# A change to a kernel

A Trainium2 kernel in Tile. Each change is traced through the code before it is run; then its result is given, and at the end why.

## The inputs

The reference program's inputs, by name, type and shape:

~~~text
x: float32 [3125, 256]
src: int32 [53125]
dst: int32 [53125]
edge_type_16: int32 [53125]
edge_weight: float32 [53125]
L0_gnn_thetas: float32 [3, 256, 256]
L0_gnn_phis: float32 [3, 256, 256]
L0_gnn_gammas: float32 [3, 256]
L0_gnn_betas: float32 [3, 256]
L1_gnn_basis1: float32 [8, 256, 256]
L1_gnn_att1: float32 [16, 8]
L1_gnn_root1: float32 [256, 256]
L1_gnn_bias1: float32 [256]
L1_gnn_ln1_g: float32 [256]
L1_gnn_ln1_b: float32 [256]
L1_gnn_basis2: float32 [8, 256, 256]
L1_gnn_att2: float32 [16, 8]
L1_gnn_root2: float32 [256, 256]
L1_gnn_bias2: float32 [256]
L1_gnn_ln2_g: float32 [256]
L1_gnn_ln2_b: float32 [256]
L2_gnn_W: float32 [256, 256]
L2_gnn_b: float32 [256]
L3_gnn_Wqkv: float32 [256, 768]
L3_gnn_bqkv: float32 [768]
L3_gnn_ln_attn_g: float32 [256]
L3_gnn_ln_attn_b: float32 [256]
L3_gnn_ln_res_g: float32 [256]
L3_gnn_ln_res_b: float32 [256]
L3_gnn_W_in: float32 [256, 1024]
L3_gnn_b_in: float32 [1024]
L3_gnn_W_out: float32 [1024, 256]
L3_gnn_b_out: float32 [256]
~~~

## The kernel

This version passes the check below. Parts that the changes do not touch are left out, as marked.

~~~python
from contextlib import ExitStack
import numpy as np
import concourse.bass as bass
import concourse.tile as tile
from concourse import mybir
from concourse._compat import with_exitstack
F32 = mybir.dt.float32
BF = mybir.dt.bfloat16
I32 = mybir.dt.int32
AF = mybir.ActivationFunctionType
OP = mybir.AluOpType
AX = mybir.AxisListType
PSUM = bass.MemoryType.PSUM
DRAM = bass.MemoryType.DRAM
N = 3125
E = 53125
D = 256
T = 25
KS = [42, 24, 22, 21, 20, 20, 19, 18, 18, 17, 17, 17, 16, 16, 15, 15, 14, 14, 14, 13, 13, 12, 11, 10, 9]
NRS = [128] * 24 + [53]
SO = [sum(KS[:j]) for j in range(T)]
S = sum(KS)
EP, EC = 125, 425
PADF = 48
EPS = 1e-5
KP = [k + 1 for k in KS]
def windows(kp, nr):
    nch = -(-nr * kp // 128)
    win = []
    for c in range(nch):
        n0 = 128 * c // kp
        n1 = min((128 * c + 127) // kp, nr - 1)
        win.append((n0, n1))
    return win
WIN = [windows(KP[j], NRS[j]) for j in range(T)]
NCH = [len(w) for w in WIN]
WID = [max(b - a + 1 for a, b in w) for w in WIN]
CO = [sum(NCH[:j]) for j in range(T)]
SC = sum(NCH)
# ... lines 40 to 44 left out
MTOT = _o
def emask_np():
    m = np.zeros((128, MTOT), np.float32)
    for j in range(T):
        kp, o, w = KP[j], MOFF[(KP[j], NRS[j])], WID[j]
        for c, (n0, n1) in enumerate(WIN[j]):
            for e in range(128):
                n = (128 * c + e) // kp
                if n <= n1:
                    m[e, o + c * w + n - n0] = 1.0
    return m
def extra():
    return {"emask": emask_np()}
ORD3 = [22, 0] + list(range(1, 22)) + [23, 24]
def bc(t, free, off=0, parts=None):
    a = t if isinstance(t, bass.AP) else t[:]
    p = list(a.ap[0])
    if parts is not None:
        p = [p[0], parts]
    return bass.AP(tensor=a.tensor, offset=a.offset + off, ap=[p] + [list(f) for f in free])
class Kern:
    def __init__(self, tc, ins, out, stop=None):
        self.tc, self.nc, self.i, self.out, self.stop = tc, tc.nc, ins, out, stop
        self.done = False
    def gather(self, out, table, idx, axis=0):
        self.nc.gpsimd.indirect_dma_start(
            out=out, out_offset=None, in_=table,
            in_offset=bass.IndirectOffsetOnAxis(ap=idx, axis=axis))
    def run(self):
        with ExitStack() as ctx:
            self.top(ctx)
    def top(self, ctx):
        tc, nc = self.tc, self.nc
        self.cst = ctx.enter_context(tc.tile_pool(name="cst", bufs=1))
        self.dr = ctx.enter_context(tc.tile_pool(name="dr", bufs=1, space=DRAM))
        self.constants()
        self.pos = self.cst.tile([128, S], I32, name="pos_nm")
        self.mask = self.cst.tile([128, S], F32, name="mask_nm")
        self.nperm = self.cst.tile([128, T], I32, name="nperm")
        self.nf = self.cst.tile([128, T], F32, name="nf")
        self.key = self.cst.tile([128, T], F32, name="keyp")
        self.flg = self.cst.tile([128, 2 * T + 5], F32, name="flg")
        nc.vector.memset(self.flg, 0.0)
        self.idxb = self.cst.tile([128, T], I32, name="idxb")
        self.etab = self.dr.tile([(2 * PADF + E) * 3], F32, name="etab")
        self.tabs = [self.dr.tile([T * 128, 257 if l == 0 else 256], F32, name=f"ptab{l}") for l in range(3)]
        self.x1t = self.dr.tile([T * 128, 256], F32, name="x1t")
        self.h1t = self.dr.tile([T * 128, 256], F32, name="h1t")
        self.yt = self.dr.tile([T * 128, 256], F32, name="yt")
        self.qvt = self.dr.tile([T * 128, 512], F32, name="qvt")
        self.kt = self.dr.tile([T * 128, 256], F32, name="kt")
        self.fl = [self.dr.tile([3, 128 * KP[j]], F32, name=f"fl{j}") for j in range(T)]
        self.xpc = ExitStack()
        xpp = self.xpc.enter_context(tc.tile_pool(name="xpp", bufs=1, side="right"))
        self.xp = [xpp.tile([128, D], F32, name=f"xp{j}") for j in range(T)]
        with ExitStack() as c0:
            self.xT = c0.enter_context(tc.tile_pool(name="xTp", bufs=1, side="right")).tile([128, 2, T * 128], F32, name="xT")
            with ExitStack() as c1:
# ... lines 103 to 105 left out
                ep = c0.enter_context(tc.tile_pool(name="em", bufs=1, side="right"))
                self.coef = ep.tile([128, SC, 16], F32, name="coef")
                self.emi = ep.tile([128, SC], I32, name="emi")
# ... lines 109 to 123 left out
        bad = self.cst.tile([1, 1], I32, name="bad")
        with tc.tile_pool(name="fin", bufs=1) as fp, tc.tile_pool(name="finp", bufs=1, space=PSUM) as fpp:
            fs = fp.tile([128, 1], F32, name="fs")
            nc.vector.tensor_reduce(fs, self.flg, AX.X, OP.add)
            ps = fpp.tile([1, 1], F32, name="fps")
# ... lines 129 to 134 left out
    def dump(self, tiles, key):
        if self.stop != key:
            return False
        for j in range(T):
            nr = NRS[j]
            self.scatter(tiles[j][:nr], j)
        self.done = True
        return True
    def scatter(self, src, j):
        nr = NRS[j]
        self.nc.gpsimd.indirect_dma_start(
            out=self.out, out_offset=bass.IndirectOffsetOnAxis(ap=self.nperm[:nr, j:j + 1], axis=0),
            in_=src, in_offset=None)
    def constants(self):
        nc, cst = self.nc, self.cst
        it = cst.tile([128, 128], I32, name="it_pf")
        nc.gpsimd.iota(it, pattern=[[1, 128]], base=0, channel_multiplier=-1)
        self.ident = cst.tile([128, 128], F32, name="ident")
        nc.vector.tensor_scalar(self.ident, it, 0.0, None, OP.is_equal)
        self.uincl = cst.tile([128, 128], F32, name="uincl")
        nc.vector.tensor_scalar(self.uincl, it, 0.0, None, OP.is_ge)
        self.ustr = cst.tile([128, 128], F32, name="ustr")
        nc.vector.tensor_scalar(self.ustr, it, 0.0, None, OP.is_gt)
        self.ltstr = cst.tile([64, 64], F32, name="ltstr")
        nc.vector.tensor_scalar(self.ltstr, it[:64, :64], 0.0, None, OP.is_lt)
        self.sh64 = cst.tile([64, 128], F32, name="sh64")
        nc.vector.tensor_scalar(self.sh64, it[:64, :], 64.0, None, OP.is_equal)
        self.ones = cst.tile([128, 128], F32, name="ones")
        nc.vector.memset(self.ones, 1.0)
        self.ioc = cst.tile([128, 128], F32, name="ioc")
        nc.gpsimd.iota(self.ioc, pattern=[[1, 128]], base=0, channel_multiplier=0,
                       allow_small_or_imprecise_dtypes=True)
        self.iocb = cst.tile([128, 128], BF, name="iocb")
        nc.vector.tensor_copy(self.iocb, self.ioc)
        self.iop = cst.tile([128, 1], F32, name="iop")
        nc.gpsimd.iota(self.iop, pattern=[[0, 1]], base=0, channel_multiplier=1,
                       allow_small_or_imprecise_dtypes=True)
        self.kcb = cst.tile([128, T], F32, name="kcb")
        for j in range(T):
            nc.vector.memset(self.kcb[:, j:j + 1], float((PADF - KS[j] - 1) * 3))
        self.real = cst.tile([128, T], F32, name="real")
        nc.vector.memset(self.real, 1.0)
        nc.vector.tensor_scalar(self.real[:, T - 1:T], self.iop, 53.0, None, OP.is_lt)
    def wL0(self, ctx):
        nc, tc = self.nc, self.tc
        wp = ctx.enter_context(tc.tile_pool(name="w0", bufs=1))
        self.w0 = [wp.tile([128, 2, 512], F32, name=f"w0_{l}") for l in range(3)]
        self.gam = wp.tile([128, 3, 2], F32, name="gam")
        self.bet = wp.tile([128, 3, 2], F32, name="bet")
# ... lines 184 to 186 left out
        with tc.tile_pool(name="w0l", bufs=2) as lp, tc.tile_pool(name="w0p", bufs=2, space=PSUM) as pp:
            for l in range(3):
                th = lp.tile([128, 2, 256], F32, name="th")
                ph = lp.tile([128, 2, 256], F32, name="ph")
# ... lines 191 to 193 left out
                for s, w in enumerate((th, ph)):
                    ps = pp.tile([128, 2, 256], F32, name="wps")
# ... lines 196 to 199 left out
    def pre(self, ctx):
        nc, tc = self.nc, self.tc
        p = ctx.enter_context(tc.tile_pool(name="pre", bufs=1))
        pp = ctx.enter_context(tc.tile_pool(name="prep", bufs=2, space=PSUM))
        p2 = ctx.enter_context(tc.tile_pool(name="prep2", bufs=2, space=PSUM))
        dsti = p.tile([EP, EC + 1], I32, name="dsti")
        nc.vector.memset(dsti[:, EC:EC + 1], -1)
        nc.sync.dma_start(dsti[:, :EC], self.i["dst"].rearrange("(p c) -> p c", p=EP))
        raw = p.tile([EP, 3, EC], I32, name="raw")
# ... lines 209 to 212 left out
        for c in range(T):
            nc.scalar.dma_start(self.xp[c][:NRS[c]], xi[c * 128:c * 128 + NRS[c]])
        lo_i = p.tile([EP, EC + 1], I32, name="lo_i")
        lob = p.tile([EP, EC + 1], BF, name="lob")
        hib = p.tile([EP, EC + 1], BF, name="hib")
# ... lines 218 to 222 left out
        hp = hctx.enter_context(tc.tile_pool(name="hist", bufs=1))
        ohl = hp.tile([EP, 64, EC + 1], BF, name="ohl")
        ohh = hp.tile([EP, 49, EC + 1], BF, name="ohh")
# ... lines 226 to 229 left out
        tabi = p.tile([EP, EC, 3], F32, name="tabi")
# ... lines 231 to 233 left out
        zt = p.tile([1, PADF * 3], F32, name="zt")
# ... lines 235 to 239 left out
        for c in range(T):
            nr = NRS[c]
            tp = p2.tile([128, 2, 128], F32, name="tp")
            for k in range(2):
                nc.tensor.transpose(tp[:, k, :nr], self.xp[c][:nr, k * 128:(k + 1) * 128], self.ident[:nr, :nr])
            nc.scalar.copy(xTo[:, :, c * 128:c * 128 + nr], tp[:, :, :nr])
        cps = pp.tile([64, 49], F32, name="cps", tag="sm")
        for c in range(EC):
            nc.tensor.matmul(cps, ohl[:, :, c], ohh[:, :, c], start=(c == 0), stop=(c == EC - 1))
        c64 = p.tile([64, 49], F32, name="c64")
        nc.vector.tensor_copy(c64, cps)
        hctx.close()
        pl = ctx.enter_context(tc.tile_pool(name="prel", bufs=1))
        pt = pl.tile([128, T, 257], F32, name="pt")
        for c in range(T):
            nr = NRS[c]
            pq = p2.tile([128, 256], F32, name="pq")
            for k in range(2):
                nc.tensor.matmul(pq[:nr], xTo[:, k, c * 128:c * 128 + nr], self.w0[0][:, k, :256], start=(k == 0), stop=(k == 1))
            nc.scalar.copy(pt[:nr, c, :256], pq[:nr])
        cp = pp.tile([128, T], F32, name="cp", tag="sm")
        nc.tensor.matmul(cp, self.ident[:64, :], bc(c64, [[2, 25]]), start=True, stop=False)
        nc.tensor.matmul(cp[:, :24], self.sh64, bc(c64, [[2, 24]], off=1), start=False, stop=True)
        cnt = p.tile([128, T], F32, name="cnt")
        nc.vector.tensor_copy(cnt, cp)
        cum = p.tile([128, T], F32, name="cum")
# ... lines 266 to 268 left out
        ep = pp.tile([128, T], F32, name="ep", tag="sm")
        nc.tensor.matmul(ep, self.uincl, cnt, start=True, stop=False)
        nc.tensor.matmul(ep, self.ones, cum, start=False, stop=True)
        epi = p.tile([128, T], I32, name="epi")
        nc.vector.tensor_copy(epi, ep)
        pay = p.tile([128, T, 5], BF, name="pay")
        e0 = p.tile([128, T], I32, name="e0")
# ... lines 276 to 281 left out
        kb = p.tile([128, T], F32, name="kb")
# ... lines 283 to 285 left out
        oh = pl.tile([128, T, 64], BF, name="ohk")
        nc.vector.tensor_tensor(oh, bc(pay, [[5, T], [0, 64]], off=2), bc(self.iocb, [[0, T], [1, 64]]), OP.is_equal)
        ce = p.tile([128, T + 1, 64], BF, name="ce")
# ... lines 289 to 291 left out
        rr = p.tile([128, 64], F32, name="rr")
        nc.vector.tensor_copy(rr, ce[:, T])
        tk = pp.tile([64, 1], F32, name="tk", tag="sm")
        nc.tensor.matmul(tk, rr, self.ones[:, 0:1], start=True, stop=True)
        tb = p.tile([64, 128], F32, name="tb")
        nc.vector.tensor_copy(tb, bc(tk, [[0, 128]]))
        bp = pp.tile([128, 64], F32, name="bp", tag="sm")
        nc.tensor.matmul(bp, self.ustr, rr, start=True, stop=False)
        nc.tensor.matmul(bp, tb, self.ltstr, start=False, stop=True)
        b_s = p.tile([128, 64], F32, name="b_s")
        nc.vector.tensor_copy(b_s, bp)
        w = p.tile([128, T, 64], F32, name="w")
        nc.vector.tensor_tensor(w, ce[:, :T], bc(b_s, [[0, T], [1, 64]]), OP.add)
        nc.vector.tensor_tensor(w, w, oh, OP.mult)
        posf = p.tile([128, T], F32, name="posf")
        nc.vector.tensor_reduce(posf, w, AX.X, OP.add)
        nc.vector.tensor_copy(pt[:, :, 256], posf)
        posi = p.tile([128, T], I32, name="posi")
        nc.vector.tensor_copy(posi, posf)
        pli = p.tile([128, T], I32, name="pli")
        plo = p.tile([128, T], F32, name="plo")
        phb = p.tile([128, T], BF, name="phb")
        nc.vector.tensor_scalar(pli, posi, 127, None, OP.bitwise_and)
        nc.vector.tensor_copy(plo, pli)
        phi_ = p.tile([128, T], I32, name="phi")
        nc.vector.tensor_scalar(phi_, posi, 7, None, OP.arith_shift_right)
        nc.vector.tensor_copy(phb, phi_)
        ohj = p.tile([128, T, T], BF, name="ohj")
        nc.vector.tensor_tensor(ohj, bc(phb, [[1, T], [0, T]]), bc(self.iocb, [[0, T], [1, T]]), OP.is_equal)
        mvp = p.tile([128, T, 5, T], BF, name="mvp")
        nc.vector.tensor_tensor(mvp, bc(ohj, [[T, T], [0, 5], [1, T]]), bc(pay, [[5, T], [1, 5], [0, T]]), OP.mult)
        ohr = p.tile([128, T, 128], BF, name="ohr")
        ip = pp.tile([128, 5, T], F32, name="ip", tag="sm")
# ... lines 325 to 327 left out
        ip_s = p.tile([128, 5, T], F32, name="ip_s")
        nc.vector.tensor_copy(ip_s, ip)
        ef = p.tile([128, T], F32, name="ef")
# ... lines 331 to 339 left out
    def spawn(self, gen):
        self.pend.append(gen)
    def tick(self, n=1):
        for _ in range(n):
            for g in list(self.pend):
                try:
                    next(g)
                except StopIteration:
                    self.pend.remove(g)
    def drain(self):
        while self.pend:
            self.tick()
    def L0(self, ctx):
        nc, tc = self.nc, self.tc
        bp = ctx.enter_context(tc.tile_pool(name="l0b", bufs=3))
        gp = ctx.enter_context(tc.tile_pool(name="l0g", bufs=9))
        wk = ctx.enter_context(tc.tile_pool(name="l0w", bufs=2))
        st = ctx.enter_context(tc.tile_pool(name="l0s", bufs=1))
        pq_ = ctx.enter_context(tc.tile_pool(name="l0pq", bufs=2, space=PSUM))
        tp_ = ctx.enter_context(tc.tile_pool(name="l0tp", bufs=2, space=PSUM))
        pp_ = ctx.enter_context(tc.tile_pool(name="l0pp", bufs=3, space=PSUM))
        ep = ctx.enter_context(tc.tile_pool(name="emp", bufs=2))
        eps_ = ctx.enter_context(tc.tile_pool(name="emps", bufs=1, space=PSUM))
        self.pend = []
        blks, sels, fls = {}, {}, {}
        att = st.tile([16, 16], F32, name="att")
        nc.scalar.dma_start(att[:, :8], self.i["L1_gnn_att1"])
        nc.scalar.dma_start(att[:, 8:], self.i["L1_gnn_att2"])
        is15 = st.tile([16, 1], F32, name="is15")
        nc.vector.tensor_scalar(is15, self.iop[:16], 15.0, None, OP.is_equal)
        def checks():
            f = self.flg
            kc = st.tile([128, T], F32, name="kc")
            nc.vector.scalar_tensor_tensor(kc, self.key, 3.0, self.kcb, OP.mult, OP.add)
            nc.vector.tensor_scalar(f[:, T:2 * T], kc, float(3 * PADF), None, OP.is_gt)
            with tc.tile_pool(name="chk", bufs=1) as cp:
                sd = cp.tile([EP, 3, EC], I32, name="c_sd")
# ... lines 377 to 381 left out
                t = cp.tile([EP, EC], F32, name="c_t")
                nc.vector.tensor_tensor(t, sd[:, 2], sd[:, 1], OP.is_lt)
                nc.vector.tensor_reduce(f[:EP, 2 * T:2 * T + 1], t, AX.X, OP.add)
                a = cp.tile([EP, 2, EC], I32, name="c_a")
                q = cp.tile([EP, 2, EC], I32, name="c_q")
                g = cp.tile([EP, 2, EC], I32, name="c_g")
                w = cp.tile([EP, 2, EC], F32, name="c_w")
                v = t
                r = cp.tile([EP, 4], F32, name="c_r")
                ri = cp.tile([EP, 2, 4], I32, name="c_ri")
                rf = cp.tile([EP, 8], F32, name="c_rf")
# ... lines 393 to 408 left out
                ps = tp_.tile([128, 2, 128], F32, name="tp")
# ... lines 410 to 413 left out
        def fetch(j):
            K, nr = KS[j], NRS[j]
            blk = bp.tile([128, KS[0] + 1, 3], F32, name="blk")
            tot = (2 * PADF + E) * 3
# ... lines 418 to 422 left out
            d = bp.tile([128, KS[0]], F32, name="dsel")
            sel = bp.tile([128, KS[0]], I32, name="sel")
# ... lines 425 to 427 left out
        def fetch2(j):
            K, nr, blk = KS[j], NRS[j], blks[j]
            nc.vector.tensor_tensor(self.flg[:nr, j:j + 1], blk[:nr, K:K + 1, 0], self.nf[:nr, j:j + 1], OP.not_equal)
            fl = bp.tile([128, 3, KP[0]], F32, name="fl")
            if nr < 128:
                nc.vector.memset(fl, 0.0)
            nc.vector.tensor_scalar(fl[:nr, 0, K:K + 1], self.iop[:nr], float(128 * j), None, OP.add)
            nc.vector.tensor_copy(fl[:nr, 1, :K + 1], blk[:nr, :K + 1, 1])
            nc.vector.tensor_tensor(fl[:nr, 2, :K], blk[:nr, :K, 2], self.mask[:nr, SO[j]:SO[j] + K], OP.mult)
            nc.vector.tensor_copy(fl[:nr, 2, K:K + 1], blk[:nr, K:K + 1, 2])
            fls[j] = fl
        def fetch_x(j):
            nr = NRS[j]
            self.gather(self.xp[j][:nr], self.i["x"], self.nperm[:nr, j:j + 1])
            yield
            yield
            tp = tp_.tile([128, 2, 128], F32, name="tp")
            for k in range(2):
                nc.tensor.transpose(tp[:, k, :nr], self.xp[j][:nr, k * 128:(k + 1) * 128], self.ident[:nr, :nr])
            yield
            nc.scalar.copy(self.xT[:, :, j * 128:j * 128 + nr], tp[:, :, :nr])
        def emprep(j):
            kp, nch, nr = KP[j], NCH[j], NRS[j]
            fl = self.fl[j]
            ema = ep.tile([KP[0], 128], F32, name="ema")
# ... lines 453 to 455 left out
            ps = eps_.tile([128, 512], F32, name="emps")
# ... lines 457 to 459 left out
            for c0 in range(0, nch, 8):
                g = min(8, nch - c0)
                et = ep.tile([16, 1024], F32, name="et16")
                ew = ep.tile([16, 1024], F32, name="ew16")
# ... lines 464 to 472 left out
                ps = eps_.tile([128, 512], F32, name="emps")
# ... lines 474 to 476 left out
        def epil(l, j, acc, stat):
            K, nr = KS[j], NRS[j]
            pq = pq_.tile([128, 512], F32, name="pq")
            for k in range(2):
# ... lines 481 to 487 left out
            tp = tp_.tile([128, 2, 128], F32, name="tp")
# ... lines 489 to 494 left out
        def x1gen(j):
            nr = NRS[j]
            tp = tp_.tile([128, 2, 128], F32, name="tp")
            for k in range(2):
                nc.tensor.transpose(tp[:nr, k, :], self.xT[:, k, j * 128:j * 128 + nr], self.ident)
            yield
            u = wk.tile([128, 256], F32, name="ptl", bufs=4)
            nc.vector.tensor_tensor(u[:nr], tp[:nr].rearrange("p a b -> p (a b)"), self.xp[j][:nr], OP.add)
            yield from self.ln(wk, u[:nr], self.xp[j][:nr], nr)
            nc.sync.dma_start(self.x1t[j * 128:j * 128 + nr], self.xp[j][:nr])
            yield
            yield from self.tr(tp_, self.xp[j], self.xT[:, :, j * 128:j * 128 + nr], nr)
        for l in range(3):
            stat = st.tile([128, 2, T, 6], F32, name=f"stat{l}")
            rl = 257 if l == 0 else 256
            if l == 0:
                fetch(0)
                fetch(1)
            for j in range(T):
                K, nr = KS[j], NRS[j]
                if l == 0:
                    if j + 2 < T:
# ... lines 517 to 521 left out
                acc = wk.tile([128, 4, 256], F32, name="acc", bufs=3)
                prev = None
                for ci, k0 in enumerate(range(0, K, 4)):
                    g = min(4, K - k0)
                    t = gp.tile([128, 4, 257], F32, name="g")
# ... lines 527 to 547 left out
            mv = st.tile([128, 2, 2], F32, name=f"mv{l}")
            for k in range(2):
                nc.vector.bn_aggr(mv[:, k], stat[:, k].rearrange("p a b -> p (a b)"))
            sc = st.tile([128, 2, 2], F32, name=f"sc{l}")
            ve = st.tile([128, 2], F32, name=f"ve{l}")
# ... lines 553 to 558 left out
            for c0 in range(0, N, 512):
# ... lines 560 to 562 left out
                for j in range(c0 // 128, (c1 + 127) // 128):
                    nr = NRS[j]
                    if l < 2:
                        pq = pp_.tile([128, 256], F32, name="pp")
                        for k in range(2):
                            nc.tensor.matmul(pq[:nr], self.xT[:, k, j * 128:j * 128 + nr], self.w0[l + 1][:, k, :256], start=(k == 0), stop=(k == 1))
                        ptl = wk.tile([128, 256], F32, name="ptl", bufs=4)
# ... lines 570 to 576 left out
    def ln(self, pool, u, out, nr):
        nc = self.nc
        st = pool.tile([128, 6], F32, name="ln_st", bufs=4)
        mv = pool.tile([128, 2], F32, name="ln_mv", bufs=4)
        rs = pool.tile([128, 1], F32, name="ln_rs", bufs=4)
        nc.vector.bn_stats(st[:nr], u)
        nc.vector.bn_aggr(mv[:nr], st[:nr])
        nc.vector.tensor_scalar(rs[:nr], mv[:nr, 1:2], EPS, None, OP.add)
        nc.scalar.activation(rs[:nr], rs[:nr], AF.Sqrt)
        yield
        nc.vector.reciprocal(rs[:nr], rs[:nr])
        nc.vector.tensor_scalar(out, u, mv[:nr, 0:1], rs[:nr], OP.subtract, OP.mult)
    def tr(self, psp, src, dst, nr, name="tp"):
        nc = self.nc
        tp = psp.tile([128, 2, 128], F32, name=name)
        for k in range(2):
            nc.tensor.transpose(tp[:, k, :nr], src[:nr, k * 128:(k + 1) * 128], self.ident[:nr, :nr])
        yield
        nc.scalar.copy(dst, tp[:, :, :nr])
    def lnf(self, *a):
        for _ in self.ln(*a):
            pass
    def bcl(self, pool, name, ap):
        t = pool.tile([128, ap.shape[0]], F32, name=name)
        self.nc.scalar.dma_start(t, ap.partition_broadcast(128))
        return t
    def L1(self, ctx):
        nc, tc = self.nc, self.tc
        wp = ctx.enter_context(tc.tile_pool(name="l1w", bufs=1))
        em = wp.tile([128, MTOT], F32, name="emask")
        nc.scalar.dma_start(em, self.i["emask"])
        basis, root, bias, lg, lb = [], [], [], [], []
        for li in (1, 2):
            b = wp.tile([128, 8, 2, 256], F32, name=f"basis{li}")
            nc.scalar.dma_start(b, self.i[f"L1_gnn_basis{li}"].rearrange("b (k p) o -> p b k o", p=128))
            basis.append(b)
            r = wp.tile([128, 2, 256], F32, name=f"root{li}")
# ... lines 614 to 617 left out
            bi = wp.tile([1, 256], F32, name=f"bias{li}")
# ... lines 619 to 622 left out
        w2 = wp.tile([128, 2, 256], F32, name="w2")
        nc.scalar.dma_start(w2, self.i["L2_gnn_W"].rearrange("(k p) o -> p k o", p=128))
        rc = wp.tile([128, T], F32, name="rc")
        nc.vector.tensor_scalar(rc, self.key, 1.0, None, OP.add)
        self.dinv = self.cst.tile([128, T], F32, name="dinv")
# ... lines 628 to 630 left out
        gp = ctx.enter_context(tc.tile_pool(name="l1g", bufs=24))
        wk = ctx.enter_context(tc.tile_pool(name="l1k", bufs=2))
        zp_ = ctx.enter_context(tc.tile_pool(name="l1z", bufs=2, space=PSUM))
        yp_ = ctx.enter_context(tc.tile_pool(name="l1y", bufs=1, space=PSUM))
        mvw = max(NCH[j] * WID[j] * 8 for j in range(T))
        def epil(li, j, zt, zs, halves):
            nr = NRS[j]
            q = len(halves) - 1
            self.evac(zs, zt, halves, q)
            y2 = yp_.tile([128, 256], F32, name="y2")
# ... lines 641 to 644 left out
            yp = yp_.tile([128, 256], F32, name="yp")
# ... lines 646 to 651 left out
            t = wk.tile([128, 256], F32, name="t")
            nc.scalar.activation(t[:nr], yp[:nr], AF.Copy, scale=rc[:nr, j:j + 1])
            u = wk.tile([128, 256], F32, name="u")
# ... lines 655 to 658 left out
            if li == 0:
                hh = wk.tile([128, 256], F32, name="hh")
# ... lines 661 to 664 left out
            else:
# ... lines 666 to 668 left out
                xt = wk.tile([128, 2, 128], F32, name="xt")
                yield from self.tr(yp_, self.xp[j], xt[:, :, :nr], nr)
                yw = yp_.tile([128, 256], F32, name="yw")
# ... lines 672 to 674 left out
                hh = wk.tile([128, 256], F32, name="hh")
                nc.scalar.activation(hh[:nr], yw[:nr], AF.Copy, scale=self.dinv[:nr, j:j + 1])
                nc.sync.dma_start(self.yt[j * 128:j * 128 + nr], hh[:nr])
        for li in range(2):
            table = (self.x1t, self.h1t)[li]
            for j in range(T):
                K, kp, nr, nch, wd = KS[j], KP[j], NRS[j], NCH[j], WID[j]
                mv = wk.tile([128, mvw], F32, name="mv")
                o = MOFF[(kp, nr)]
                nc.vector.tensor_tensor(
                    mv[:, :nch * wd * 8].rearrange("p (c w b) -> p c w b", c=nch, w=wd),
                    bc(em, [[wd, nch], [1, wd], [0, 8]], off=o),
                    bc(self.coef, [[16, nch], [0, wd], [1, 8]], off=CO[j] * 16 + li * 8), OP.mult)
                halves = [(0, min(nr, 64))] + ([(64, nr)] if nr > 64 else [])
                zt = [zp_.tile([128, 2, 512], F32, name="z") for _ in halves]
                first = [True, True]
                zs = wk.tile([128, 2, 8, 128], F32, name="zs")
                done = 0
                for c in range(nch):
                    g = gp.tile([128, 256], F32, name="gx")
                    self.gather(g, table[:N], self.emi[:, CO[j] + c:CO[j] + c + 1])
                    n0, n1 = WIN[j][c]
                    for q, (a, b) in enumerate(halves):
# ... lines 698 to 705 left out
                        first[q] = False
                    if done == 0 and len(halves) == 2 and n1 >= 64 and (c + 1 == nch or WIN[j][c + 1][0] >= 64):
                        self.evac(zs, zt, halves, 0)
                        done = 1
                    if c % 2 == 1 or kp < 16:
                        self.tick()
                self.spawn(epil(li, j, zt, zs, halves))
            self.drain()
        self.dump(self.xp, "x2")
    def evac(self, zs, zt, halves, q):
        a, b = halves[q]
        for h in range(2):
            self.nc.scalar.copy(zs[:, h, :, a:b], bc(zt[q], [[1, 8], [8, b - a]], off=h * 512))
    def L23(self, ctx):
        nc, tc = self.nc, self.tc
        wp = ctx.enter_context(tc.tile_pool(name="l3w", bufs=1))
        b2 = self.bcl(wp, "b2", self.i["L2_gnn_b"])
        wq = wp.tile([128, 2, 768], F32, name="wq")
        win = wp.tile([128, 2, 1024], F32, name="win")
        wout = wp.tile([128, 8, 256], F32, name="wout")
        bq = wp.tile([1, 768], F32, name="bq")
        bi = wp.tile([128, 8], F32, name="bi")
        bo = wp.tile([1, 256], F32, name="bo")
        gb = wp.tile([128, 4, 2], F32, name="gb")
# ... lines 730 to 741 left out
        with tc.tile_pool(name="l3wp", bufs=1, space=PSUM) as pp:
            ps = pp.tile([1, 768], F32, name="wps")
# ... lines 744 to 748 left out
            ps = pp.tile([128, 8], F32, name="bps")
# ... lines 750 to 753 left out
            for k in range(2):
                nc.vector.tensor_scalar(wq[:, k, :256], wq[:, k, :256], gb[:, 0, k:k + 1], 1.0 / 16.0, OP.mult, OP.mult)
                nc.vector.tensor_scalar(wq[:, k, 256:], wq[:, k, 256:], gb[:, 0, k:k + 1], None, OP.mult)
                nc.vector.tensor_scalar(win[:, k], win[:, k], gb[:, 2, k:k + 1], None, OP.mult)
        self.pend = []
        with ExitStack() as c1:
            gp = c1.enter_context(tc.tile_pool(name="l2g", bufs=10))
            wk = c1.enter_context(tc.tile_pool(name="l2k", bufs=3))
            pp = c1.enter_context(tc.tile_pool(name="l2p", bufs=2, space=PSUM))
            def epil2(j, acc):
                nr = NRS[j]
                u = wk.tile([128, 256], F32, name="u")
                nc.vector.scalar_tensor_tensor(u[:nr], acc[:nr], self.dinv[:nr, j:j + 1], b2[:nr], OP.mult, OP.add)
                nc.vector.scalar_tensor_tensor(u[:nr], u[:nr], 0.0, self.xp[j][:nr], OP.max, OP.add)
                yield from self.ln(wk, u[:nr], self.xp[j][:nr], nr)
                h = wk.tile([128, 256], F32, name="h")
                yield from self.ln(wk, self.xp[j][:nr], h[:nr], nr)
                yield
                ht = wk.tile([128, 2, 128], F32, name="ht")
                yield from self.tr(pp, h, ht[:, :, :nr], nr)
                qp = pp.tile([128, 768], F32, name="qp")
# ... lines 775 to 779 left out
                qs = wk.tile([128, 768], F32, name="qs")
# ... lines 781 to 784 left out
            for j in range(T):
                K, nr = KS[j], NRS[j]
                acc = wk.tile([128, 256], F32, name="acc", bufs=4)
                nc.sync.dma_start(acc[:nr], self.yt[j * 128:j * 128 + nr])
                nc.vector.tensor_scalar(acc[:nr], acc[:nr], 2.0, None, OP.mult)
                for k0 in range(0, K, 4):
                    g = gp.tile([128, 4, 256], F32, name="g2")
                    for k in range(min(4, K - k0)):
                        s = SO[j] + k0 + k
                        self.gather(g[:nr, k], self.yt[:N], self.pos[:nr, s:s + 1])
                        nc.vector.scalar_tensor_tensor(acc[:nr], g[:nr, k], self.mask[:nr, s:s + 1], acc[:nr], OP.mult, OP.add)
                    self.tick()
                self.spawn(epil2(j, acc))
            self.drain()
            if self.dump(self.xp, "x3"):
                return
        gp = ctx.enter_context(tc.tile_pool(name="l3g", bufs=12))
        wk = ctx.enter_context(tc.tile_pool(name="l3k", bufs=2))
        pp = ctx.enter_context(tc.tile_pool(name="l3p", bufs=1, space=PSUM))
        def lna(u, out, nr):
            st = wk.tile([128, 6], F32, name="la_st", bufs=4)
            mv = wk.tile([128, 2], F32, name="la_mv", bufs=4)
            rs = wk.tile([128, 2], F32, name="la_rs", bufs=4)
            nc.vector.bn_stats(st[:nr], u)
            nc.vector.bn_aggr(mv[:nr], st[:nr])
            nc.vector.tensor_scalar(rs[:nr, 0:1], mv[:nr, 1:2], EPS, None, OP.add)
            nc.scalar.activation(rs[:nr, 0:1], rs[:nr, 0:1], AF.Sqrt)
            yield
            nc.vector.reciprocal(rs[:nr, 0:1], rs[:nr, 0:1])
            nc.vector.scalar_tensor_tensor(rs[:nr, 1:2], mv[:nr, 0:1], -1.0, rs[:nr, 0:1], OP.mult, OP.mult)
            yield
            nc.scalar.activation(out, u, AF.Identity, bias=rs[:nr, 1:2], scale=rs[:nr, 0:1])
        def score(g, kk, k0, gn, sc, nr):
            pr = wk.tile([128, 4, 256], F32, name="pr", bufs=5)
            nc.vector.tensor_tensor(pr[:nr, :gn], g[:nr, :gn, :256], bc(kk, [[0, gn], [1, 256]], parts=nr), OP.mult)
            nc.vector.tensor_reduce(sc[:nr, k0:k0 + gn], pr[:nr, :gn].rearrange("p g (h d) -> p g h d", d=32), AX.X, OP.add)
        def epil3(j, sc, mb, groups):
            K, nr = KS[j], NRS[j]
            nc.vector.tensor_tensor(sc[:nr, 1:K + 1], sc[:nr, 1:K + 1], bc(mb, [[1, K], [0, 8]], parts=nr), OP.add)
            m = wk.tile([128, 3, 8], F32, name="m")
            nc.vector.tensor_reduce(m[:nr, 0], sc[:nr, :K + 1].rearrange("p k h -> p h k"), AX.X, OP.max)
            nc.vector.tensor_tensor(sc[:nr, :K + 1], sc[:nr, :K + 1], bc(m, [[0, K + 1], [1, 8]], parts=nr), OP.subtract)
            nc.scalar.activation(sc[:nr, :K + 1], sc[:nr, :K + 1], AF.Exp)
            yield
            nc.vector.tensor_reduce(m[:nr, 1], sc[:nr, :K + 1].rearrange("p k h -> p h k"), AX.X, OP.add)
            nc.vector.reciprocal(m[:nr, 2], m[:nr, 1])
            ap_ = pp.tile([128, 256], F32, name="ap", bufs=2)
            for gi, (g, k0, gn) in enumerate(groups):
                pr = wk.tile([128, 4, 256], F32, name="pr", bufs=5)
                nc.vector.tensor_tensor(pr[:nr, :gn].rearrange("p g (h d) -> p g h d", d=32),
                                        bc(g, [[512, gn], [32, 8], [1, 32]], off=256, parts=nr),
                                        bc(sc, [[8, gn], [1, 8], [0, 32]], off=k0 * 8, parts=nr), OP.mult)
                for k in range(gn):
                    nc.tensor.matmul(ap_[:nr], self.ident[:nr, :nr], pr[:nr, k], start=(k0 + k == 0), stop=(k0 + k == K))
                if gi % 2 == 1:
                    yield
            yield
            xx = wk.tile([128, 256], F32, name="xx", bufs=3)
            nc.vector.tensor_tensor(xx[:nr].rearrange("p (h d) -> p h d", d=32), ap_[:nr].rearrange("p (h d) -> p h d", d=32),
                                    bc(m, [[1, 8], [0, 32]], off=16, parts=nr), OP.mult)
            nc.vector.tensor_tensor(xx[:nr], xx[:nr], self.xp[j][:nr], OP.add)
            y = wk.tile([128, 256], F32, name="y", bufs=3)
            yield from lna(xx[:nr], y[:nr], nr)
            yield
            yt = wk.tile([128, 2, 128], F32, name="yt")
            yield from self.tr(pp, y, yt[:, :, :nr], nr)
            hp = pp.tile([128, 8, 128], F32, name="hp")
            gt = wk.tile([128, 8, 128], F32, name="gt")
            for f in range(8):
                for k in range(2):
                    nc.tensor.matmul(hp[:, f, :nr], win[:, k, f * 128:(f + 1) * 128], yt[:, k, :nr], start=(k == 0), stop=(k == 1))
                if f == 3:
                    yield
            yield
            for f in range(8):
                nc.scalar.activation(gt[:, f, :nr], hp[:, f, :nr], AF.Gelu, bias=bi[:, f:f + 1])
            yield
            op = pp.tile([128, 256], F32, name="op")
            nc.tensor.matmul(op[:nr], self.ones[0:1, :nr], bo, start=True, stop=False)
            nc.tensor.matmul(op[:nr], self.ident[:nr, :nr], self.xp[j][:nr], start=False, stop=False)
            for f in range(8):
                nc.tensor.matmul(op[:nr], gt[:, f, :nr], wout[:, f], start=False, stop=(f == 7))
            yield
            nc.vector.tensor_tensor(xx[:nr], op[:nr], xx[:nr], OP.add)
            fo = wk.tile([128, 256], F32, name="fo")
            yield from lna(xx[:nr], fo[:nr], nr)
            yield
            self.scatter(fo[:nr], j)
        for j in ORD3:
            K, nr = KS[j], NRS[j]
            kk = wk.tile([128, 256], F32, name="kk", bufs=3)
            nc.sync.dma_start(kk[:nr], self.kt[j * 128:j * 128 + nr])
            mb = wk.tile([128, KS[0]], F32, name="mb", bufs=3)
            nc.vector.tensor_scalar(mb[:nr, :K], self.mask[:nr, SO[j]:SO[j] + K], 1e30, -1e30, OP.mult, OP.add)
            sc = wk.tile([128, KP[0], 8], F32, name="sc", bufs=3)
            groups = []
            for k0 in range(0, K + 1, 4):
                gn = min(4, K + 1 - k0)
                g = gp.tile([128, 4, 512], F32, name="g3")
                for k in range(gn):
# ... lines 885 to 888 left out
                    self.gather(g[:nr, k], self.qvt[:N], self.pos[:nr, s:s + 1])
                groups.append((g, k0, gn))
                score(g, kk, k0, gn, sc, nr)
                self.tick(2 if K > 14 else 3)
            self.spawn(epil3(j, sc, mb, groups))
        self.drain()
    def slow(self, ctx):
        nc, tc = self.nc, self.tc
        P, C = EP, EC
        NT = 25
        big = ctx.enter_context(tc.tile_pool(name="sb", bufs=1))
        edst = big.tile([P, 4, C], I32, name="s_e")
# ... lines 901 to 904 left out
        efl = big.tile([P, 2, C], F32, name="s_f")
        nc.vector.tensor_copy(efl[:, 0], edst[:, 1])
        nc.sync.dma_start(efl[:, 1], self.i["edge_weight"].rearrange("(p c) -> p c", p=P))
        xs = big.tile([P, NT, 256], F32, name="s_x")
        nc.sync.dma_start(xs, self.i["x"].rearrange("(t p) d -> p t d", p=P))
        dr = ctx.enter_context(tc.tile_pool(name="sdr", bufs=1, space=DRAM))
        tab = dr.tile([N, 256], F32, name="s_tab")
        htab = dr.tile([N, 4096], F32, name="s_h")
        qvt = dr.tile([N, 768], F32, name="s_qkv")
        scd = dr.tile([E, 8], F32, name="s_sc")
        mtd = dr.tile([N, 8], F32, name="s_m")
        ps2 = ctx.enter_context(tc.tile_pool(name="sps", bufs=2, space=PSUM))
        sm = ctx.enter_context(tc.tile_pool(name="ssm", bufs=2))
        dinv = big.tile([P, NT], F32, name="s_dinv")
        cnt = big.tile([P, NT], F32, name="s_cnt")
        def trn(src, dst):
            tp = ps2.tile([128, 2, 128], F32, name="s_tp")
            for k in range(2):
                nc.tensor.transpose(tp[:, k, :P], src[:, k * 128:(k + 1) * 128], self.ident[:P, :P])
            nc.scalar.copy(dst, tp[:, :, :P])
        def segsum(acc, width, build):
            with tc.tile_pool(name="sgg", bufs=2) as g, tc.tile_pool(name="sg1", bufs=1) as g1:
                io = g1.tile([P, N], F32, name="s_io")
                nc.gpsimd.iota(io, pattern=[[1, N]], base=0, channel_multiplier=0, allow_small_or_imprecise_dtypes=True)
                nc.vector.memset(acc, 0.0)
                with tc.For_i(0, C, 1) as c:
                    ix = g.tile([P, 4], I32, name="s_ix")
                    nc.vector.tensor_copy(ix.rearrange("p (a b) -> p a b", b=1), edst[:, :, bass.ds(c, 1)])
                    fx = g.tile([P, 2], F32, name="s_fx")
                    nc.vector.tensor_copy(fx.rearrange("p (a b) -> p a b", b=1), efl[:, :, bass.ds(c, 1)])
                    msg = g.tile([P, width], F32, name="s_msg")
                    build(g, c, ix, fx, msg)
                    oh = g.tile([P, N], F32, name="s_oh")
                    nc.vector.tensor_scalar(oh, io, fx[:, 0:1], None, OP.is_equal)
                    for t in range(NT):
                        ps = ps2.tile([P, width], F32, name="s_ps")
                        nc.tensor.matmul(ps, oh[:, t * P:(t + 1) * P], msg, start=True, stop=True)
                        nc.vector.tensor_tensor(acc[:, t], acc[:, t], ps, OP.add)
        with tc.tile_pool(name="sl0", bufs=1) as b0:
            with ExitStack() as c1:
                self.wL0(c1)
                hT = b0.tile([128, 2, N], F32, name="s_hT")
                pT = b0.tile([128, 2, N], F32, name="s_pT")
                qT = b0.tile([128, 2, N], F32, name="s_qT")
                aT = b0.tile([128, 2, N], F32, name="s_aT")
                for t in range(NT):
                    trn(xs[:, t], hT[:, :, t * P:(t + 1) * P])
                for l in range(3):
                    for c0 in range(0, N, 512):
                        c1_ = min(c0 + 512, N)
                        for w, dst in enumerate((pT, qT)):
                            for o in range(2):
                                ps = ps2.tile([128, 512], F32, name="s_ps")
# ... lines 958 to 962 left out
                    with tc.For_i(0, E, P) as i:
                        sd = sm.tile([1, 2, P], I32, name="s_sd")
# ... lines 965 to 972 left out
                    stt = sm.tile([128, 2, 7, 6], F32, name="s_st")
                    mv = sm.tile([128, 2, 2], F32, name="s_mv")
                    sc = sm.tile([128, 3, 2], F32, name="s_sc2")
# ... lines 976 to 987 left out
            for t in range(NT):
                tp = ps2.tile([128, 2, 128], F32, name="s_tp")
# ... lines 990 to 993 left out
        big2 = ctx.enter_context(tc.tile_pool(name="sb2", bufs=1))
        hs = big2.tile([P, NT, 256], F32, name="s_hs")
        acc = big2.tile([P, NT, 264], F32, name="s_acc")
        with tc.tile_pool(name="sl1", bufs=1) as b1:
            nc.vector.tensor_copy(hs, xs)
            for li in (1, 2):
                with tc.tile_pool(name="sl1w", bufs=1) as bw, tc.tile_pool(name="sl1k", bufs=1) as bk:
                    bas = bw.tile([128, 8, 2, 256], F32, name="s_bas")
                    nc.sync.dma_start(bas, self.i[f"L1_gnn_basis{li}"].rearrange("b (k p) o -> p b k o", p=128))
                    attb = bw.tile([128, 128], F32, name="s_att")
                    nc.sync.dma_start(attb, self.i[f"L1_gnn_att{li}"].rearrange("r b -> (r b)").partition_broadcast(128))
                    wr = bw.tile([128, 2, 16, 256], F32, name="s_wr")
# ... lines 1006 to 1009 left out
                    for t in range(NT):
                        ht = bk.tile([128, 2, P], F32, name="s_ht")
                        trn(hs[:, t], ht)
                        ho = bk.tile([P, 4096], F32, name="s_ho")
                        for r in range(0, 16, 2):
                            ps = ps2.tile([128, 512], F32, name="s_ps")
# ... lines 1016 to 1019 left out
                def bm(g, c, ix, fx, msg):
                    gx = g.tile([P, 256], F32, name="s_gx")
                    self.gather(gx, htab.rearrange("n (r d) -> (n r) d", r=16), ix[:, 3:4])
                    nc.vector.tensor_scalar(msg[:, :256], gx, fx[:, 1:2], None, OP.mult)
                    nc.vector.memset(msg[:, 256:257], 1.0)
                segsum(acc[:, :, :257], 257, bm)
                with tc.tile_pool(name="sl1p", bufs=1) as bw, tc.tile_pool(name="sl1q", bufs=2) as bk:
                    root = bw.tile([128, 2, 256], F32, name="s_root")
# ... lines 1028 to 1035 left out
                    for t in range(NT):
                        o15 = bk.tile([P, 256], F32, name="s_o15")
                        nc.sync.dma_start(o15, htab[t * P:(t + 1) * P, 15 * 256:])
                        ht = bk.tile([128, 2, P], F32, name="s_ht")
                        trn(hs[:, t], ht)
                        ps = ps2.tile([128, 512], F32, name="s_ps")
# ... lines 1042 to 1055 left out
        def gather_tab(g, c, ix, fx, msg):
            self.gather(msg, tab[:], ix[:, 0:1])
        with tc.tile_pool(name="sl2", bufs=1) as bw, tc.tile_pool(name="sl2k", bufs=2) as bk:
            w2 = bw.tile([128, 2, 256], F32, name="s_w2")
            nc.sync.dma_start(w2, self.i["L2_gnn_W"].rearrange("(k p) o -> p k o", p=128))
            b2 = self.bcl(bw, "s_b2", self.i["L2_gnn_b"])
            for t in range(NT):
                ht = bk.tile([128, 2, P], F32, name="s_ht")
                trn(xs[:, t], ht)
                ps = ps2.tile([128, 512], F32, name="s_ps")
# ... lines 1066 to 1070 left out
            for t in range(NT):
                u = bk.tile([P, 256], F32, name="s_u")
# ... lines 1073 to 1076 left out
        with tc.tile_pool(name="sl3", bufs=1) as bw, tc.tile_pool(name="sl3k", bufs=2) as bk:
            wq = bw.tile([128, 2, 768], F32, name="s_wq")
# ... lines 1079 to 1082 left out
            for t in range(NT):
                h = bk.tile([P, 256], F32, name="s_u")
# ... lines 1085 to 1087 left out
                ht = bk.tile([128, 2, P], F32, name="s_ht")
                trn(h, ht)
                qk = bk.tile([P, 768], F32, name="s_qk")
                for a, b in ((0, 512), (512, 768)):
                    ps = ps2.tile([128, 512], F32, name="s_ps")
# ... lines 1093 to 1098 left out
            with tc.For_i(0, C, 1) as c:
                ix = sm.tile([P, 2], I32, name="s_ix2")
                nc.vector.tensor_copy(ix.rearrange("p (a b) -> p a b", b=1), edst[:, :2, bass.ds(c, 1)])
                gs = bk.tile([P, 768], F32, name="s_gs")
                gd = bk.tile([P, 768], F32, name="s_gd")
# ... lines 1104 to 1106 left out
                sc = sm.tile([P, 8], F32, name="s_s8")
                nc.vector.tensor_reduce(sc, gs[:, :256].rearrange("p (h d) -> p h d", d=32), AX.X, OP.add)
                nc.sync.dma_start(scv[:, bass.ds(c, 1), :], sc.rearrange("p (a b) -> p a b", a=1))
            with tc.tile_pool(name="s_m1", bufs=1) as mp:
                mt = mp.tile([8, N], F32, name="s_mt")
                nc.vector.memset(mt, -3e38)
                with tc.For_i(0, E, P) as i:
                    sd = sm.tile([1, 2, P], I32, name="s_sd")
                    nc.sync.dma_start(sd[:, 1], self.i["dst"][bass.ds(i, P)].rearrange("(a b) -> a b", a=1))
                    sr = sm.tile([P, 8], F32, name="s_sr")
                    nc.sync.dma_start(sr, scd[bass.ds(i, P), :])
                    tp = ps2.tile([128, 2, 128], F32, name="s_tp")
                    nc.tensor.transpose(tp[:8, 0, :P], sr, self.ident[:P, :P])
                    st = sm.tile([8, P], F32, name="s_sT")
# ... lines 1121 to 1124 left out
                for t in range(NT):
                    tp = ps2.tile([128, 2, 128], F32, name="s_tp")
                    nc.tensor.transpose(tp[:P, 0, :8], mt[:, t * P:(t + 1) * P], self.ident[:8, :8])
                    sr = sm.tile([P, 8], F32, name="s_sr")
                    nc.vector.tensor_copy(sr, tp[:P, 0, :8])
                    nc.sync.dma_start(mtd[t * P:(t + 1) * P], sr)
            def bm3(g, c, ix, fx, msg):
                gx = g.tile([P, 768], F32, name="s_g3")
                self.gather(gx, qvt[:], ix[:, 0:1])
                gm = g.tile([P, 8], F32, name="s_gm")
                self.gather(gm, mtd[:], ix[:, 1:2])
                sc = g.tile([P, 8], F32, name="s_s9")
                nc.sync.dma_start(sc.rearrange("p (a b) -> p a b", a=1), scv[:, bass.ds(c, 1), :])
                nc.vector.tensor_tensor(sc, sc, gm, OP.subtract)
                nc.scalar.activation(msg[:, 256:], sc, AF.Exp)
                nc.vector.tensor_tensor(msg[:, :256].rearrange("p (h d) -> p h d", d=32),
                                        gx[:, 512:].rearrange("p (h d) -> p h d", d=32),
                                        bc(msg, [[1, 8], [0, 32]], off=256), OP.mult)
            segsum(acc, 264, bm3)
        with tc.tile_pool(name="sl4", bufs=1) as bw, tc.tile_pool(name="sl4k", bufs=2) as bk:
# ... lines 1145 to 1147 left out
            win = bw.tile([128, 2, 1024], F32, name="s_win")
            nc.sync.dma_start(win, self.i["L3_gnn_W_in"].rearrange("(k p) o -> p k o", p=128))
            wout = bw.tile([128, 8, 256], F32, name="s_wout")
            nc.sync.dma_start(wout, self.i["L3_gnn_W_out"].rearrange("(k p) o -> p k o", p=128))
            bi = bw.tile([128, 8], F32, name="s_bi")
            with nc.allow_non_contiguous_dma(reason="small"):
                nc.sync.dma_start(bi, self.i["L3_gnn_b_in"].rearrange("(k p) -> p k", p=128))
            for t in range(NT):
                rs = bk.tile([P, 8], F32, name="s_rs")
                nc.vector.tensor_scalar(rs, acc[:, t, 256:], 1e-30, None, OP.max)
                nc.vector.reciprocal(rs, rs)
                xx = bk.tile([P, 256], F32, name="s_xx")
# ... lines 1160 to 1162 left out
                y = bk.tile([P, 256], F32, name="s_y")
# ... lines 1164 to 1168 left out
                yt = bk.tile([128, 2, P], F32, name="s_yt")
                trn(y, yt)
                gt = bk.tile([128, 8, P], F32, name="s_gt")
                for f in range(8):
                    ps = ps2.tile([128, 512], F32, name="s_ps")
# ... lines 1174 to 1176 left out
                ps = ps2.tile([128, 512], F32, name="s_ps")
# ... lines 1178 to 1182 left out
def emit(tc, ins, out, stop=None):
    Kern(tc, ins, out, stop).run()
_INS = ['x', 'src', 'dst', 'edge_type_16', 'edge_weight', 'L0_gnn_thetas', 'L0_gnn_phis', 'L0_gnn_gammas',
# ... lines 1186 to 1189 left out
def kernel(**inputs):
# ... lines 1191 to 1194 left out
    for name in _INS + ["emask"]:
        a = np.ascontiguousarray(inputs[name]) if name != "emask" else emask_np()
        arrays[f"in_{name}_dram"] = a
        args[name] = nc.dram_tensor(f"in_{name}_dram", a.shape, mybir.dt.from_np(a.dtype), kind="ExternalInput").ap()
    out = nc.dram_tensor("out_0_dram", (N, D), F32, kind="ExternalOutput").ap()
# ... lines 1200 to 1204 left out
~~~

## The check

Each version is built for the chip and then run in the instruction-level simulator with its race detector on. The run must end, and the outputs must be finite and agree with the reference within bounds. A version can fail by a data race, a semaphore race, a deadlock, NaN or inf, wrong values, a read of memory that it has not written, or a refusal by the build. The simulator fills memory that was never written with NaN and refuses most reads of bytes that still belong to an earlier tile. Tile gives a tile its slot at its first write; tiles of one tag take their slots in the order in which the code first writes them, while other ready work may be reordered; a deadlock over slots is found when the kernel is built.

## Change 1, to the kernel above

~~~diff
--- before.py
+++ after.py
@@ -339,13 +339,14 @@
         nc.scalar.dma_start(t0[3072:3125], pt[:53, 24])
     def spawn(self, gen):
         self.pend.append(gen)
-    def tick(self, n=1):
+    def tick(self, n=1, pend=None):
+        pend = self.pend if pend is None else pend
         for _ in range(n):
-            for g in list(self.pend):
+            for g in list(pend):
                 try:
                     next(g)
                 except StopIteration:
-                    self.pend.remove(g)
+                    pend.remove(g)
     def drain(self):
         while self.pend:
             self.tick()
@@ -798,6 +799,7 @@
             self.drain()
             if self.dump(self.xp, "x3"):
                 return
+        self.pend2 = []
         gp = ctx.enter_context(tc.tile_pool(name="l3g", bufs=12))
         wk = ctx.enter_context(tc.tile_pool(name="l3k", bufs=2))
         pp = ctx.enter_context(tc.tile_pool(name="l3p", bufs=1, space=PSUM))
@@ -821,10 +823,11 @@
         def epil3(j, sc, mb, groups):
             K, nr = KS[j], NRS[j]
             nc.vector.tensor_tensor(sc[:nr, 1:K + 1], sc[:nr, 1:K + 1], bc(mb, [[1, K], [0, 8]], parts=nr), OP.add)
-            m = wk.tile([128, 3, 8], F32, name="m")
+            m = wk.tile([128, 3, 8], F32, name="m", bufs=4)
             nc.vector.tensor_reduce(m[:nr, 0], sc[:nr, :K + 1].rearrange("p k h -> p h k"), AX.X, OP.max)
             nc.vector.tensor_tensor(sc[:nr, :K + 1], sc[:nr, :K + 1], bc(m, [[0, K + 1], [1, 8]], parts=nr), OP.subtract)
             nc.scalar.activation(sc[:nr, :K + 1], sc[:nr, :K + 1], AF.Exp)
+            yield
             yield
             nc.vector.tensor_reduce(m[:nr, 1], sc[:nr, :K + 1].rearrange("p k h -> p h k"), AX.X, OP.add)
             nc.vector.reciprocal(m[:nr, 2], m[:nr, 1])
@@ -836,8 +839,10 @@
                                         bc(sc, [[8, gn], [1, 8], [0, 32]], off=k0 * 8, parts=nr), OP.mult)
                 for k in range(gn):
                     nc.tensor.matmul(ap_[:nr], self.ident[:nr, :nr], pr[:nr, k], start=(k0 + k == 0), stop=(k0 + k == K))
-                if gi % 2 == 1:
-                    yield
+                yield
+            self.pend2.append(post3(j, ap_, m))
+        def post3(j, ap_, m):
+            nr = NRS[j]
             yield
             xx = wk.tile([128, 256], F32, name="xx", bufs=3)
             nc.vector.tensor_tensor(xx[:nr].rearrange("p (h d) -> p h d", d=32), ap_[:nr].rearrange("p (h d) -> p h d", d=32),
@@ -845,6 +850,7 @@
             nc.vector.tensor_tensor(xx[:nr], xx[:nr], self.xp[j][:nr], OP.add)
             y = wk.tile([128, 256], F32, name="y", bufs=3)
             yield from lna(xx[:nr], y[:nr], nr)
+            yield
             yield
             yt = wk.tile([128, 2, 128], F32, name="yt")
             yield from self.tr(pp, y, yt[:, :, :nr], nr)
@@ -889,9 +895,12 @@
                     self.gather(g[:nr, k], self.qvt[:N], self.pos[:nr, s:s + 1])
                 groups.append((g, k0, gn))
                 score(g, kk, k0, gn, sc, nr)
-                self.tick(2 if K > 14 else 3)
+                self.tick(2)
+                self.tick(1 if K > 14 else 2, self.pend2)
             self.spawn(epil3(j, sc, mb, groups))
-        self.drain()
+        while self.pend or self.pend2:
+            self.tick(2)
+            self.tick(1, self.pend2)
     def slow(self, ctx):
         nc, tc = self.nc, self.tc
         P, C = EP, EC
~~~

### Trace

1. The hunks in order.
   - `tick` gains a `pend` argument and works on that list.
   - `self.pend2 = []` is added before the `l3g`, `l3k` and `l3p` pools.
   - In `epil3`, tag `m` goes from 2 to 4 slots, and a second `yield` follows the Exp.
   - The group loop of `epil3` yields after every group instead of every second one. Its end appends `post3(j, ap_, m)` to `pend2`, and `post3` takes over the rest (tags `xx`, `y`, `la_*`, `yt`, `gt`, `fo`; PSUM `tp`, `hp`, `op`).
   - `post3` has one more `yield` after the first `lna`.
   - The main loop calls `tick(2)`, then `tick(1 or 2, self.pend2)`, and the final drain runs both lists.

2. `tick`. An empty `pend2` is not `None`, so the list passed is the one used. Removal works on a copy's elements. L0, L1 and the `l2` part call `tick()` and still get `self.pend`. `post3` is defined before the loop that first runs `epil3`. Names close here.

3. Step counts. `epil3` now does: step 1 up to Exp; step 2 nothing (between the two yields); step 3 the sum, the reciprocal and group 0; one group per step after that; a last step that appends `post3`. With G groups that is G+3 calls. `post3` takes 14 calls: `xx` is first written at call 2, `y` at 4, `tp` at 6, `hp` at 7, Gelu at 9, `op` at 10, the second `lna` at 11 to 13, scatter at 14.
   G comes from `range(0, K + 1, 4)`: block 22 has 3, block 0 (K=42) 11, block 1 (K=24) 7, blocks 2 to 5 6, blocks 6 to 13 5, blocks 14 to 21 4, blocks 23 and 24 3.

4. Post-stage tags: can two posts collide? Numbering `pend2` ticks from block 0's first group, posts start at 3 (block 22), 18 (block 0), 23, 29, 35, 41, 47, 51, 56, 61, 66, 71, 76, 81, 86, 90, 97, 105, 113, 121, 129, 137, 145 (block 21), 149 (23), 153 (24).
   - `xx` lives from call 2 to call 13, 11 ticks, with 3 slots. The smallest distance between a post and the third after it is 14 (47 to 61, 76 to 90). Closed.
   - `hp` (one slot, calls 7 to 9) needs a gap of 2, and `tp` and `op` a gap of 1. The smallest gap is 4 (47 to 51), and the list runs the older first. Closed.
   - `la_rs` (4 slots) spans calls 2 to 4 and 11 to 13. With gaps of at least 4 this stays within 4.

5. `ap` (`bufs=2`) and `m` (`bufs=4`). `ap` is written from epil step 3 and last read at post call 2. Block 0: `epil3` needs 14 calls, block 1 gives 2·7 = 14, so its post starts at tick 18 and reads `ap` at tick 19. The `ap` of block 1 starts in block 2's second group and that of block 2 in block 3. Two live at most, so both tags hold. `m` read at `off=16` is `m[:, 2]`, written by the reciprocal in step 3. PSUM in `l3p`: `ap` 2 banks, `tp` 1, `hp` 2 (4 KiB), `op` 1, in all 6 of 8 as before. Two extra `m` slots are 96 bytes each before padding; no space concern.

6. `sc`, `mb`, `kk` (3 slots). `sc` is last read by `epil3`'s last group, in the next block. Block 21 needs 7 calls and block 23 gives 6, but all of its groups are already consumed by then, and no later `sc` competes. Closed.

7. `g3` (`bufs=12`): does the later start of the weighted pass leave slots for the gathers? Each `g` is read by `score` and again in `epil3` by `bc(g, [[512, gn], [32, 8], [1, 32]], off=256, parts=nr)`, so it holds its slot until that epil step.
   Number the tiles: block 22 takes 0 to 2, block 0 takes 3 to 13, block 1 takes 14 to 20.
   During block 0, `epil3(22)` reaches groups 0, 1 and 2 at its calls 3, 4 and 5, by block 0's third group. So tiles 0 to 2 are gone before tile 12 needs a slot.
   At the end of block 0, 11 tiles are held. Block 1's first group writes tile 14: 12 held. Then `self.tick(2)` runs step 1 (Exp) and step 2, which is empty because of the added `yield`. No `g` is consumed.
   Block 1's second group then writes tile 15 and needs a thirteenth slot. Its first possible release, tile 3, is read by step 3, which the code emits in that second group's `tick(2)`, after the gather and after `score`.

8. Can reordering rescue this? The Vector work of step 3 depends on `sc`, `m` and tile 3, none of which needs tile 15, so it might be hoisted. But it writes a `pr` tile, and `score` for tile 15 also writes `pr = wk.tile([128, 4, 256], F32, name="pr", bufs=5)`, earlier in the code. Tiles of one tag are first written in code order. So the `pr` of step 3 cannot come before the `pr` of `score(15)`; that one reads tile 15; tile 15 waits for tile 3's slot; tile 3 is released only after step 3's product. The ring is closed, and a free `pr` slot does not help because the order is the obstacle.

9. Does the same count break the version before? There the single `yield` after Exp let the second call in block 1's first group consume groups 0 and 1 (the yield stood at `gi % 2 == 1`). Two `g` slots were released in code before tile 15, and four more per group after that. The 12 slots were exactly enough: 11 + 1. The new empty step removes that margin. Tile 15's printed gather into `g[:nr, k]` stands whatever the hidden lines inside the `g3` loop decide.

10. Weighing. The two-list schedule, PSUM tags, `xx` and `m` all hold. The `g3` ring fails at the second group of block 1 on every schedule, since it follows from slot counts and tag order. No data race or stale read is needed for it, and the build would meet it before any run. The forecast is a deadlock over slots.

Verdict before the run: it deadlocks (chance of passing: 4 in 100).

### Result

The version deadlocked.

~~~text
DeadlockException: Deadlock detected!
Tile g3_21248 (needed by I-21251, InstDMACopy from kernel.py::70) is waiting for a slot of tag 'g3' (without tag= or offset=, a tile's tag is its name) of pool 'l3g' (bufs=12); all of that tag's slots are held by g3_20971, g3_20990, g3_21021, g3_21043, g3_21070, g3_21088, g3_21105, g3_21121, g3_21141, g3_21168, g3_21192, g3_21218.
Tile kk_21813 (needed by I-21814, InstDMACopy from kernel.py::882) is waiting for a slot of tag 'kk' (without tag= or offset=, a tile's tag is its name) of pool 'l3k' (bufs=3); all of that tag's slots are held by kk_21213, kk_21418, kk_21601.
Tile mb_21815 (needed by I-21816, InstTensorScalarPtr from kernel.py::884) is waiting for a slot of tag 'mb' (without tag= or offset=, a tile's tag is its name) of pool 'l3k' (bufs=3); all of that tag's slots are held by mb_21215, mb_21420, mb_21603.
Tile op_21881 (needed by I-21882, InstMatmult from kernel.py::869) is waiting for a slot of tag 'op' (without tag= or offset=, a tile's tag is its name) of pool 'l3p' (bufs=1); all of that tag's slots are held by op_21703.
If the tiles on a line above must be live at the same time, raise bufs= for their tag or give some of them another tag.
  line 1209, in kernel: with tile.TileContext(nc) as tc:
~~~

## Trying a fix

Step 7 found it: `g3_21248` is tile 15; eleven block-0 tiles, `g3_20971` to `g3_21192`, and tile 14, `g3_21218`, hold all 12 slots. The `kk`, `mb` and `op` lines name later tiles. Removing the empty `yield` after Exp restores a release before tile 15 and costs no space.

~~~diff
--- before.py
+++ after.py
@@ -829,5 +829,4 @@
             nc.scalar.activation(sc[:nr, :K + 1], sc[:nr, :K + 1], AF.Exp)
             yield
-            yield
             nc.vector.tensor_reduce(m[:nr, 1], sc[:nr, :K + 1].rearrange("p k h -> p h k"), AX.X, OP.add)
             nc.vector.reciprocal(m[:nr, 2], m[:nr, 1])
~~~

Block 1's first `tick(2)` now runs Exp and then group 0, whose product releases tile 3 before tile 15; two tiles go per group afterwards. `epil3` takes G+2 calls, so posts shift: the smallest gap is 3 ticks (86 to 89), enough for `hp`, `tp` and `op`. The third-later `xx` comes at least 13 ticks on against a life of 11. `ap` stays at two live. Hidden space limits remain a small risk, through the two added `m` slots. Chance of passing: 91 in 100.

The patched version passed the check.

The run confirms that one release before tile 15 is enough for the `g3` ring, and that the later stages and the space fit in this check; the patched version was not run on a chip. The patch cures the fault. It gives up the empty step between the Exp and the sum, and keeps the two lists, `post3`, its extra `yield` and the four `m` slots, none of which was tested alone.

## Why change 1 failed

The deciding rule is given with the check: tiles of one tag are first written in code order. The first product that could free a `g3` slot writes its `pr` after the `pr` of the blocked `score`, so it cannot be moved ahead. Before the change, the second call in block 1's first group put two of those products ahead of the next gather.

On a chip. The build stops while the instructions are being ordered, so no program exists and nothing reaches a chip.

On a chip. The build stops while the instructions are being ordered, so no program exists and nothing reaches a chip.

The trace in hindsight. The forecast was right, by the real cause. Steps 7 and 8 decided it, and both hold: step 7 counts the 12 held tiles, and step 8 closes the ring through the `pr` order. The run of the failing version does not test the slot lifetimes of steps 4 to 6. The patched version keeps the same post stage and passed, but `epil3` takes G+2 calls there, so some posts start earlier and the smallest gap is 3 instead of 4. The verdict rests on no left-out line. What step 2 says of the `tick()` calls in L0, and step 9 of the hidden lines in the `g3` loop, cannot be checked in the printed code.

To carry over. When an extra `yield` delays a generator that releases pool tiles, count the tiles of that tag held when the next one is first written. Check also whether the releasing instruction first writes a tile of a tag that the blocked code writes earlier, since then it cannot be moved ahead.
